# A change to a kernel

A Trainium2 kernel in raw Bass. Each change is traced through the code before it is run; then its result is given, and at the end why.

## The inputs

The reference program's inputs, by name, type and shape:

~~~text
x: float32 [128, 128, 256]
adj: bool [128, 128, 128]
L0_gnn_Wq: float32 [256, 256]
L0_gnn_Wk: float32 [256, 256]
L0_gnn_Wv: float32 [256, 256]
L0_gnn_Wo: float32 [256, 256]
L0_gnn_bo: float32 [256]
L1_gnn_Wq: float32 [256, 256]
L1_gnn_Wk: float32 [256, 256]
L1_gnn_Wv: float32 [256, 256]
L1_gnn_Wo: float32 [256, 256]
L1_gnn_bo: float32 [256]
L2_gnn_Wq: float32 [256, 256]
L2_gnn_Wk: float32 [256, 256]
L2_gnn_Wv: float32 [256, 256]
L2_gnn_Wo: float32 [256, 256]
L2_gnn_bo: float32 [256]
L3_gnn_map_w: float32 [256, 256]
L3_gnn_map_b: float32 [256]
L3_gnn_q_w: float32 [256, 256]
L3_gnn_q_b: float32 [256]
L3_gnn_k_w: float32 [256, 256]
L3_gnn_k_b: float32 [256]
L3_gnn_gcn_map_w: float32 [256, 256]
L3_gnn_gcn_map_b: float32 [256]
L3_gnn_gcn_W: float32 [32, 32]
~~~

## The kernel

This version passes the check below. Parts that the changes do not touch are left out, as marked.

~~~python
from contextlib import ExitStack
import concourse.bass as bass
from concourse import mybir
F32 = mybir.dt.float32
F32R = mybir.dt.float32r
BF16 = mybir.dt.bfloat16
U8 = mybir.dt.uint8
I32 = mybir.dt.int32
ALU = mybir.AluOpType
ACT = mybir.ActivationFunctionType
AX_X = mybir.AxisListType.X
P = 128
STREAMS = 2
GB = 2
MASKED = 2.0 ** 100
LN_EPS = 1e-5
HI, LO = 0, 1
SPLIT_PRODUCTS = [(HI, HI), (HI, LO), (LO, HI)]
def build(nc, x, adj, attn_w, attn_bo, gcn_w, gcn_cols, gcn_tail, out):
    B, N, D = x.shape
    LAYERS = attn_w.shape[0]
    H, DH = 4, 64
    GH, DK = 8, 32
    DC = D // P
    NT = B // (GB * STREAMS)
    GF = GB * D
    THRESHOLD = 0.1
    GSCALE = float(DK) ** -0.5
    NORM2_MIN = 1e-16
    assert N == P and DC == 2 and H * DH == D and GH * DK == D
    WQ, WK, WV, WO = range(4)
    WM, WMQ, WMK, WG = range(4)
    RAW_MT, RAW_M, RAW_QT, RAW_KT = range(4)
    with ExitStack() as ctx:
        def sb(name, shape, dt=F32):
            return ctx.enter_context(nc.sbuf_tensor(name, shape, dt))
        def sem(name):
            return ctx.enter_context(nc.semaphore(name))
        def sems(name):
            return [sem(f"{name}{s}") for s in range(STREAMS)]
# ... lines 41 to 44 left out
        ident = sb("ident", [P, P])
        ident_bf = sb("ident_bf", [P, P], BF16)
# ... lines 47 to 52 left out
        def per_stream(name, shape, dt=F32):
            return [sb(f"{name}{s}", shape, dt) for s in range(STREAMS)]
        stage = per_stream("stage", [P, GB, D])
# ... lines 56 to 58 left out
        xt = [[sb(f"xt_hi{s}", [P, DC, GB * N], F32R), sb(f"xt_lo{s}", [P, DC, GB * N], F32R)]
              for s in range(STREAMS)]
        ot = [[sb(f"ot_hi{s}", [P, DC, GB * N], F32R), sb(f"ot_lo{s}", [P, DC, GB * N], F32R)]
              for s in range(STREAMS)]
        qt = per_stream("qt", [P, DC, GB * N])
        kt = per_stream("kt", [P, DC, GB * N])
        v_rows = per_stream("v_rows", [P, GF])
        probs_all = sb("probs_all", [P, STREAMS, GB * H * N])
        probs_t_all = sb("probs_t_all", [P, STREAMS, 2, GB * H * N])
# ... lines 68 to 70 left out
        mask_raw = [mask_words[s][:].bitcast(U8) for s in range(STREAMS)]
        mask_add = per_stream("mask_add", [P, GB, N], BF16)
        neg_max = per_stream("neg_max", [P, 8])
        row_sum = per_stream("row_sum", [P, GB, GH])
# ... lines 75 to 80 left out
        mean_var = per_stream("mean_var", [P, GB, 2])
        log_var = per_stream("log_var", [P, GB])
        rstd = per_stream("rstd", [P, GB])
        RG = 2
        probs = [probs_all[:, s].rearrange("p (b h j) -> p b h j", b=GB, h=H) for s in range(STREAMS)]
        gates_t = [[probs_t_all[:, s, half].rearrange("p (b h i) -> p b h i", b=GB, h=H) for half in range(2)]
                   for s in range(STREAMS)]
        probs_t = [gates_t[s][0] for s in range(STREAMS)]
        flat = {name: [v[s][:].rearrange("p c n -> p (c n)") for s in range(STREAMS)]
                for name, v in (("m", m_rows), ("sq", square), ("q", qt), ("k", kt))}
        psum = [ctx.enter_context(nc.psum_tensor(f"psum{s}", [P, 4, 512], F32)) for s in range(STREAMS)]
        SC0, SC1, WK0, WK1 = range(4)
        x_mid = nc.dram_tensor("x_mid", [B, N, D], F32, kind="Internal").ap()
        FREED, FULL = 1, 2
        loaded = sems("loaded")
        mask_loaded = sems("mask_loaded")
        kept = sems("kept")
        stored = sems("stored")
        const_ready = sem("const_ready")
        ones_ready = sem("ones_ready")
        raw_loaded = sem("raw_loaded")
        bias_loaded = sem("bias_loaded")
        w_hi_ready = sem("w_hi_ready")
        w_split = sem("w_split")
        wo_split = sem("wo_split")
        mask_ready = sems("mask_ready")
        x_keep_ready = sems("x_keep_ready")
        xt_psum = sems("xt_psum")
        xt_hi_ready, xt_lo_ready = sems("xt_hi_ready"), sems("xt_lo_ready")
        q_psum, k_psum, v_psum = sems("q_psum"), sems("k_psum"), sems("v_psum")
        v_ready = sems("v_ready")
        scores_psum = sems("scores_psum")
        q_ready, k_ready = sems("q_ready"), sems("k_ready")
        max_ready = [sems(f"max{b}_ready") for b in range(GB)]
        exp_ready = [sems(f"exp{b}_ready") for b in range(GB)]
        rcp_ready = [sems(f"rcp{b}_ready") for b in range(GB)]
        probs_ready = [sems(f"probs{b}_ready") for b in range(GB)]
        pt_psum = [sems(f"pt{b}_psum") for b in range(GB)]
        pt_ready = [sems(f"pt{b}_ready") for b in range(GB)]
        o_psum = sems("o_psum")
        ot_hi_ready, ot_lo_ready = sems("ot_hi_ready"), sems("ot_lo_ready")
        wo_psum = sems("wo_psum")
        y_ready = sems("y_ready")
        bn_ready, mv_ready = sems("bn_ready"), sems("mv_ready")
        log_ready, rstd_ready = sems("log_ready"), sems("rstd_ready")
        x_done = sems("x_done")
        graph_raw_loaded = sem("graph_raw_loaded")
        gb_wide_ready = sem("gb_wide_ready")
        fused_psum, fused_hi_ready, fused_ready = sem("fused_psum"), sem("fused_hi_ready"), sem("fused_ready")
# ... lines 130 to 142 left out
        ATTN_ITS = LAYERS * NT
        block = ctx.enter_context(nc.Block())
        def graphs(t, s):
            return bass.ds(t * (STREAMS * GB) + s * GB, GB)
        def credit(eng, *families):
            for family in families:
                for one in family:
                    eng.sem_inc(one, 1)
        @block.sync
        def _(sp):
            for s in range(STREAMS):
                sp.sem_inc(stored[s], 16)
            def load(t, it, s, source):
                sp.wait_ge(xt_psum[s], it + FREED)
                sp.wait_ge(x_keep_ready[s], it + FREED)
                if source is x_mid:
                    sp.wait_ge(stored[s], (it - NT) * 16 + 32)
                sp.dma_start(stage[s][:], source[graphs(t, s), :, :].rearrange("b n d -> n b d")) \
                  .then_inc(loaded[s], 16)
                sp.wait_ge(mask_ready[s], it + FREED)
                sp.dma_start(mask_words[s][:], adj[graphs(t, s), :, :].rearrange("b i j -> i b j")) \
                  .then_inc(mask_loaded[s], 16)
            def store(t, it, s, target):
                sp.wait_ge(x_done[s], it + FULL)
                sp.wait_ge(stored[s], it * 16 + 16)
                sp.dma_start(target[graphs(t, s), :, :].rearrange("b n d -> n b d"),
                             x_new[s][:].rearrange("p (b d) -> p b d", b=GB)).then_inc(stored[s], 16)
            def load_raw(layer):
                if not isinstance(layer, int) or layer > 0:
                    sp.wait_ge(wo_split, layer)
                sp.dma_start(raw_w[:], attn_w[bass.ds(layer, 1)].rearrange("l m (c p) o -> p (l m) c o", p=P)) \
                  .then_inc(raw_loaded, 16)
            def load_bias(layer):
                for s in range(STREAMS):
                    sp.wait_ge(x_keep_ready[s], layer * NT + FREED)
                sp.dma_start(bias_rows[:], attn_bo[bass.ds(layer, 1)].rearrange("l p o -> p (l o)")) \
                  .then_inc(bias_loaded, 16)
            def store_both(layer, t):
                for s in range(STREAMS):
                    store(t, layer * NT + t, s, x_mid)
# ... lines 183 to 198 left out
            def load_graph_weights():
                sp.wait_ge(wo_split, LAYERS)
                sp.dma_start(raw_w[:], gcn_w[0:4].rearrange("m (c p) o -> p m c o", p=P)).then_inc(graph_raw_loaded, 16)
                sp.dma_start(raw_g[:], gcn_w[4].rearrange("(c p) o -> p c o", p=P)).then_inc(graph_raw_loaded, 16)
                sp.dma_start(cols[:], gcn_cols).then_inc(graph_raw_loaded, 16)
                sp.wait_ge(const_ready, 9)
                for r in range(P // DK):
                    sp.dma_start(tail_w[r * DK:(r + 1) * DK, r * DK:(r + 1) * DK], gcn_tail) \
                      .then_inc(graph_raw_loaded, 16)
# ... lines 208 to 212 left out
            def graph_load(t, s):
                sp.wait_ge(xt_psum[s], ATTN_ITS + t + FREED)
                sp.wait_ge(x_keep_ready[s], ATTN_ITS + FREED)
                sp.wait_ge(stored[s], (ATTN_ITS - NT + t) * 16 + 32)
                sp.dma_start(stage[s][:], x_mid[graphs(t, s), :, :].rearrange("b n d -> n b d")).then_inc(loaded[s], 16)
                sp.wait_ge(keep_ready[s], t + FREED)
                sp.wait_ge(mask_ready[s], ATTN_ITS + t + FREED)
                sp.dma_start(mask_words[s][:], adj[graphs(t, s), :, :].rearrange("b i j -> i b j")) \
                  .then_inc(mask_loaded[s], 16)
            def load_keep(t, s):
                sp.wait_ge(y_ready[s], ATTN_ITS + t + FREED)
                sp.dma_start(x_keep[s][:].rearrange("p (b d) -> p b d", b=GB),
                             x_mid[graphs(t, s), :, :].rearrange("b n d -> n b d")).then_inc(kept[s], 16)
# ... lines 226 to 245 left out
        def _(pool):
            credit(pool, mask_ready, x_keep_ready, keep_ready, x_done)
            pool.memset(ident[:], 0.0).then_inc(const_ready, 1)
            pool.wait_ge(const_ready, 1)
            pool.affine_select(out=ident[:], in_=ident[:], compare_op=ALU.not_equal, fill=1.0, base=0,
                               pattern=[[-1, P]], channel_multiplier=1).then_inc(const_ready, 1)
            pool.wait_ge(const_ready, 2)
            pool.tensor_copy(ident_bf[:], ident[:]).then_inc(const_ready, 1)
            pool.memset(tail_w[:], 0.0).then_inc(const_ready, 1)
            pool.memset(head_ones[:], 0.0).then_inc(const_ready, 1)
            pool.wait_ge(const_ready, 5)
            for r in range(P // DK):
                pool.memset(head_ones[r * DK:(r + 1) * DK, r * DK:(r + 1) * DK], 1.0).then_inc(const_ready, 1)
                pool.wait_ge(const_ready, 6 + r)
            def mask_term(it, s):
                landed, freed = it * 16 + 16, it + FREED
                pool.compute_val(landed)
                pool.compute_val(freed)
                pool.wait_ge(const_ready, 9)
                pool.wait_ge(mask_loaded[s], landed)
                pool.wait_ge(scores_psum[s], freed)
                pool.tensor_scalar(mask_add[s][:], mask_raw[s], -1.0, MASKED, ALU.add, ALU.mult) \
                    .then_inc(mask_ready[s], 1)
            def add_bias(it, s, layer):
                pool.wait_ge(bias_loaded, layer * 16 + 16)
                pool.wait_ge(loaded[s], it * 16 + 16)
                pool.wait_ge(y_ready[s], it + FREED)
                pool.tensor_tensor(x_keep[s][:].rearrange("p (b f) -> p b f", b=GB), stage[s][:],
                                   bias_rows[:].unsqueeze(1).to_broadcast([P, GB, D]), ALU.add) \
                    .then_inc(x_keep_ready[s], 1)
            def norm_rows(it, s):
                full, unstored = it + FULL, it * 16 + 16
                pool.compute_val(full)
                pool.compute_val(unstored)
                pool.wait_ge(const_ready, 9)
                pool.wait_ge(rstd_ready[s], full)
                pool.wait_ge(stored[s], unstored)
                for b in range(GB):
                    last = pool.tensor_scalar(x_new[s][:, b * D:(b + 1) * D], y_sum[s][:, b * D:(b + 1) * D],
                                              mean_var[s][:, b, 0:1], rstd[s][:, b:b + 1], ALU.subtract, ALU.mult)
                last.then_inc(x_done[s], 1)
            def attention(before, now, nxt, next_layer):
                for s, other, summed in ((0, 1, before), (1, 0, now)):
                    if nxt is not None:
                        mask_term(nxt, s)
                    if summed is not None:
                        norm_rows(summed, other)
                    if nxt is not None:
                        add_bias(nxt, s, next_layer)
# ... lines 295 to 307 left out
            def graph_masks(t, s):
                landed, summed, added = t * 16 + (ATTN_ITS * 16 + 16), t + (ATTN_ITS + FREED), t * 2 + FREED
                for count in (landed, summed, added):
                    pool.compute_val(count)
                pool.wait_ge(const_ready, 9)
                pool.wait_ge(mask_loaded[s], landed)
                pool.wait_ge(y_ready[s], summed)
# ... lines 315 to 320 left out
            def graph(now, nxt):
                for s in range(STREAMS):
                    if nxt is not None:
                        graph_masks(nxt, s)
                    if now is not None:
                        norm_rows(ATTN_ITS + now, s)
# ... lines 327 to 331 left out
        def _(pe):
            credit(pe, xt_psum, v_psum, scores_psum, *pt_psum, o_psum, wo_psum, g_pair_psum, *gt_psum)
            credit(pe, q_psum, k_psum, m_psum, ss_psum, g_out_psum, out_rows_psum)
            def split_product(dst, left, right):
                n = len(SPLIT_PRODUCTS) * DC
                for i, (a, b) in enumerate(SPLIT_PRODUCTS):
                    for c in range(DC):
                        k = i * DC + c
                        last = pe.matmul(dst, left[a](c), right[b](c), start=(k == 0), stop=(k == n - 1))
                return last
            def transpose_rows(s, bank, rows):
                for b in range(GB):
                    for c in range(DC):
                        o = c * GB * N + b * N
                        last = pe.transpose(psum[s][:, bank, o:o + N], rows[:, b, c * P:(c + 1) * P], ident[:])
                return last
            def project_t(s, bank, slot):
                for m in range(DC):
                    last = split_product(
                        psum[s][:, bank, m * GB * N:(m + 1) * GB * N],
                        [lambda c, w=w: w[:, slot, c, m * P:(m + 1) * P] for w in w_part],
                        [lambda c, v=v: v[:, c, :] for v in xt[s]])
                return last
            def project_rows(s, bank, left, slot):
                for b in range(GB):
                    last = split_product(
                        psum[s][:, bank, b * D:(b + 1) * D],
                        [lambda c, v=v: v[:, c, b * N:(b + 1) * N] for v in left],
                        [lambda c, w=w: w[:, slot, c, :] for w in w_part])
                return last
            def transpose_x(it, s):
                pe.wait_ge(loaded[s], it * 16 + 16)
                transpose_rows(s, SC1, stage[s]).then_inc(xt_psum[s], 1)
            def project_qk(it, s, layer):
                pe.wait_ge(w_split, layer + 1)
                pe.wait_ge(xt_hi_ready[s], it + FULL)
                pe.wait_ge(xt_lo_ready[s], it + FULL)
                project_t(s, WK1, WQ).then_inc(q_psum[s], 1)
                project_t(s, WK0, WK).then_inc(k_psum[s], 1)
            def project_v(it, s):
                pe.wait_ge(ot_hi_ready[s], it + FREED)
                pe.wait_ge(ot_lo_ready[s], it + FREED)
                project_rows(s, SC0, xt[s], WV).then_inc(v_psum[s], 1)
            def scores(it, s):
                pe.wait_ge(mask_ready[s], it + FULL)
                pe.wait_ge(q_ready[s], it + FULL)
                pe.wait_ge(k_ready[s], it + FULL)
                pe.wait_ge(v_ready[s], it + FULL)
                pe.wait_ge(y_ready[s], it + FREED)
                for r in range(RG):
                    pe.matmul(psum[s][:, SC0 + r, :].rearrange("p (c b j) -> p c b j", c=DC, b=GB), ident_bf[:],
                              mask_add[s][:].unsqueeze(1).to_broadcast([P, DC, GB, N]), start=True, stop=True)
                for c in range(DC):
                    for b in range(GB):
                        o = (c * GB + b) * N
                        for r in range(RG):
                            rows = slice(r * DH, (r + 1) * DH)
                            last = pe.matmul(psum[s][:, SC0 + r, o:o + N], qt[s][rows, c, b * N:(b + 1) * N],
                                             kt[s][rows, c, b * N:(b + 1) * N],
                                             start=False, stop=True, skip_group_check=True)
                last.then_inc(scores_psum[s], 1)
            def transpose_probs(it, s):
                for b in range(GB):
                    pe.wait_ge(probs_ready[b][s], it + FULL)
                    for h in range(H):
                        last = pe.transpose(psum[s][:, WK0 + b, h * N:(h + 1) * N], probs[s][:, b, h, :], ident[:])
                    last.then_inc(pt_psum[b][s], 1)
            def weighted_values(it, s):
                for r in range(RG):
                    pe.wait_ge(pt_ready[r][s], it + FULL)
                for c in range(DC):
                    for b in range(GB):
                        o = (c * GB + b) * N
                        for r in range(RG):
                            v = b * D + (c * RG + r) * DH
                            last = pe.matmul(psum[s][r * DH:(r + 1) * DH, SC0, o:o + N], v_rows[s][:, v:v + DH],
                                             probs_t[s][:, r, c * GB + b, :], start=True, stop=True)
                last.then_inc(o_psum[s], 1)
            def project_out(it, s, layer):
                pe.wait_ge(wo_split, layer + 1)
                pe.wait_ge(ot_hi_ready[s], it + FULL)
                pe.wait_ge(ot_lo_ready[s], it + FULL)
                project_rows(s, SC1, ot[s], WO).then_inc(wo_psum[s], 1)
            def attention(now, nxt, layer, next_layer):
                for s, other, ending in ((0, 1, now), (1, 0, nxt)):
                    if nxt is not None:
                        transpose_x(nxt, s)
                    if ending is not None:
                        scores(ending, other)
                    if now is not None:
                        weighted_values(now, s)
                    if nxt is not None:
                        project_qk(nxt, s, next_layer)
                    if now is not None:
                        project_out(now, s, layer)
                    if nxt is not None:
                        project_v(nxt, s)
                    if ending is not None:
                        transpose_probs(ending, other)
            def fuse_weights():
                bank = psum[0]
                pe.wait_ge(graph_raw_loaded, 16 * 7)
                pe.wait_ge(gb_wide_ready, 1)
                for i in range(2):
                    for m in range(DC):
                        for c in range(DC):
                            pe.matmul(bank[:, i, m * D:(m + 1) * D], raw_w[:, RAW_M, c, m * P:(m + 1) * P],
                                      raw_w[:, RAW_QT + i, c, :], start=(c == 0), stop=(c == DC - 1))
                for m in range(DC):
                    for c in range(DC):
                        o = m * D + c * P
                        pe.matmul(bank[:, 2, o:o + P], raw_g[:, c, m * P:(m + 1) * P], tail_w[:], start=True, stop=True)
                for i in range(2):
                    for m in range(DC):
                        for c in range(DC):
                            pe.matmul(bank[:, 3, i * DC + m:i * DC + m + 1], raw_w[:, RAW_QT + i, c, m * P:(m + 1) * P],
                                      cols[:, 0, c:c + 1], start=(c == 0), stop=(c == DC - 1))
                for c in range(DC):
                    last = pe.matmul(bank[:, 3, P + c * P:P + (c + 1) * P], gb_wide[:, c, :], tail_w[:],
                                     start=True, stop=True)
                last.then_inc(fused_psum, 1)
            def graph_transpose_x(t, s):
                pe.wait_ge(loaded[s], (ATTN_ITS + t) * 16 + 16)
                transpose_rows(s, 3, stage[s]).then_inc(xt_psum[s], 1)
            def graph_project_m(t, s):
                pe.wait_ge(xt_hi_ready[s], ATTN_ITS + t + FULL)
                pe.wait_ge(xt_lo_ready[s], ATTN_ITS + t + FULL)
                project_t(s, 3, WM).then_inc(m_psum[s], 1)
            def graph_project_q(t, s):
                project_t(s, 0, WMQ).then_inc(q_psum[s], 1)
            def graph_project_k(t, s):
                project_t(s, 1, WMK).then_inc(k_psum[s], 1)
            def square_sums(t, s):
                pe.wait_ge(scaled_ready[s], t + FREED)
                pe.wait_ge(sq_ready[s], t + FULL)
                for c in range(DC):
                    last = pe.matmul(psum[s][:, 2, c * GB * N:(c + 1) * GB * N], head_ones[:], square[s][:, c, :],
                                     start=True, stop=True)
                last.then_inc(ss_psum[s], 1)
            def graph_values(t, s):
                pe.wait_ge(m_ready[s], t + FULL)
                project_rows(s, 3, xt[s], WG).then_inc(v_psum[s], 1)
            def graph_pairs(t, s, half):
                if half == 0:
                    pe.wait_ge(mask_ready[s], ATTN_ITS + t + FULL)
                    pe.wait_ge(q_ready[s], ATTN_ITS + t + FULL)
                    pe.wait_ge(k_ready[s], ATTN_ITS + t + FULL)
                    pe.wait_ge(n_ready[s], t + FULL)
                    pe.wait_ge(v_ready[s], ATTN_ITS + t + FULL)
                else:
                    for p in range(2):
# ... lines 483 to 492 left out
                last.then_inc(g_pair_psum[s], 1)
            def transpose_gates(t, s, half, p):
                pe.wait_ge(gate_ready[p][s], t * 2 + half + FULL)
                for i in range(4):
                    last = pe.transpose(psum[s][:, p, i * N:(i + 1) * N], probs[s][:, p, i, :], ident[:])
                last.then_inc(gt_psum[p][s], 1)
            def gated_values(t, s):
                for p in range(2):
                    pe.wait_ge(gt_ready[p][s], t * 2 + 1 + FULL)
                for half in range(2):
                    for b in range(GB):
                        for r in range(4):
                            p, q = divmod(r, 2)
                            v = b * D + (4 * half + r) * DK
                            o = (half * GB + b) * N
                            last = pe.matmul(psum[s][r * DK:(r + 1) * DK, 2, o:o + N], v_rows[s][:, v:v + DK],
                                             gates_t[s][half][:, p, q * GB + b, :], start=True, stop=True)
                last.then_inc(g_out_psum[s], 1)
            def transpose_out(t, s):
                pe.wait_ge(out_t_ready[s], t + FULL)
                for b in range(GB):
                    for c in range(DC):
                        o = b * D + c * P
                        last = pe.transpose(psum[s][:, 2, o:o + P], out_t[s][:, c, b * N:(b + 1) * N], ident[:])
                last.then_inc(out_rows_psum[s], 1)
            def graph(now, nxt):
                for s, other, ending in ((0, 1, now), (1, 0, nxt)):
# ... lines 520 to 543 left out
                    if nxt is not None:
                        graph_project_q(nxt, s)
                        graph_values(nxt, s)
            pe.wait_ge(const_ready, 9)
            attention(None, 0, 0, 0)
            attention(0, 1, 0, 0)
            with pe.Fori(0, LAYERS - 1) as layer:
                first, after = layer * NT, layer * NT + NT
                with pe.Fori(1, NT - 1) as t:
                    attention(first + t, first + t + 1, layer, layer)
                attention(after - 1, after, layer, layer + 1)
                attention(after, after + 1, layer + 1, layer + 1)
            first = (LAYERS - 1) * NT
            with pe.Fori(1, NT - 1) as t:
                attention(first + t, first + t + 1, LAYERS - 1, LAYERS - 1)
            attention(ATTN_ITS - 1, None, LAYERS - 1, None)
            for s in range(STREAMS):
# ... lines 561 to 564 left out
            with pe.Fori(0, NT - 1) as t:
                graph(t, t + 1)
            graph(NT - 1, None)
        @block.scalar
        def _(act):
            credit(act, xt_hi_ready, v_ready, *exp_ready, pt_ready[1], ot_hi_ready, log_ready, rstd_ready,
                   m_ready, sq_ready, ss_log_ready, inv_norm_ready, out_t_ready, q_ready, gt_ready[1])
            def split_hi(it, s, bank):
                act.wait_ge(xt_psum[s], it + FULL)
                act.wait_ge(v_psum[s], it + FREED)
                act.activation(xt[s][HI][:].rearrange("p c n -> p (c n)"), psum[s][:, bank, :], ACT.Copy) \
                   .then_inc(xt_hi_ready[s], 1)
            def q_out(it, s):
                act.wait_ge(q_psum[s], it + FULL)
                act.wait_ge(scores_psum[s], it + FREED)
                act.activation(flat["q"][s], psum[s][:, WK1, :], ACT.Copy, scale=float(DH) ** -0.5) \
                   .then_inc(q_ready[s], 1)
            def v_out(it, s):
                act.wait_ge(v_psum[s], it + FULL)
                act.wait_ge(o_psum[s], it + FREED)
                act.activation(v_rows[s][:], psum[s][:, SC0, :], ACT.Copy).then_inc(v_ready[s], 1)
            def exps(it, s, b):
                act.wait_ge(max_ready[b][s], it + FULL)
                act.wait_ge(pt_psum[b][s], it + FREED)
                for h in range(H):
                    last = act.activation(probs[s][:, b, h, :], psum[s][:, SC0 + b, h * N:(h + 1) * N], ACT.Exp,
                                          bias=neg_max[s][:, b * H + h:b * H + h + 1],
                                          accum_out=row_sum[s][:, b, h:h + 1])
                last.then_inc(exp_ready[b][s], 1)
            def pt1(it, s):
                act.wait_ge(pt_psum[1][s], it + FULL)
                act.activation(probs_t[s][:, 1].rearrange("p h i -> p (h i)"), psum[s][:, WK1, :], ACT.Copy) \
                   .then_inc(pt_ready[1][s], 1)
            def ot_hi(it, s):
                act.wait_ge(o_psum[s], it + FULL)
                act.wait_ge(wo_psum[s], it + FREED)
                act.activation(ot[s][HI][:].rearrange("p c n -> p (c n)"), psum[s][:, SC0, :], ACT.Copy) \
                   .then_inc(ot_hi_ready[s], 1)
            def rstd_of(it, s):
                act.wait_ge(mv_ready[s], it + FULL)
                act.activation(log_var[s][:], mean_var[s][:, :, 1], ACT.Ln, bias=eps_col[:, 0:1]) \
                   .then_inc(log_ready[s], 1)
                act.wait_ge(log_ready[s], it + FULL)
                act.activation(rstd[s][:], log_var[s][:], ACT.Exp, scale=-0.5).then_inc(rstd_ready[s], 1)
            def attention(before, now, nxt):
                for s, other, ending, summed in ((0, 1, now, before), (1, 0, nxt, now)):
                    if now is not None:
                        pt1(now, s)
                    if nxt is not None:
                        split_hi(nxt, s, SC1)
                    if ending is not None:
                        exps(ending, other, 0)
                    if now is not None:
                        ot_hi(now, s)
                    if ending is not None:
                        exps(ending, other, 1)
                    if nxt is not None:
                        q_out(nxt, s)
                    if summed is not None:
                        rstd_of(summed, other)
                    if nxt is not None:
                        v_out(nxt, s)
            def m_out(t, s):
                act.wait_ge(m_psum[s], t + FULL)
                act.wait_ge(g_pair_psum[s], t * 2 + FREED)
                for c in range(DC):
                    last = act.activation(m_rows[s][:, c, :], psum[s][:, 3, c * GB * N:(c + 1) * GB * N], ACT.Identity,
                                          bias=cols[:, 0, c:c + 1])
                last.then_inc(m_ready[s], 1)
            def m_square(t, s):
                act.wait_ge(m_ready[s], t + FULL)
                act.wait_ge(n_ready[s], t + FREED)
                act.activation(flat["sq"][s], flat["m"][s], ACT.Square).then_inc(sq_ready[s], 1)
            def graph_q(t, s):
                act.wait_ge(q_psum[s], ATTN_ITS + t + FULL)
                act.wait_ge(g_pair_psum[s], t * 2 + FREED)
                for c in range(DC):
                    last = act.activation(qt[s][:, c, :], psum[s][:, 0, c * GB * N:(c + 1) * GB * N], ACT.Identity,
                                          bias=fused_b[:, 0, c:c + 1])
                last.then_inc(q_ready[s], 1)
            def graph_k(t, s):
                act.wait_ge(k_psum[s], ATTN_ITS + t + FULL)
                act.wait_ge(g_pair_psum[s], t * 2 + FREED)
                for c in range(DC):
                    last = act.activation(kt[s][:, c, :], psum[s][:, 1, c * GB * N:(c + 1) * GB * N], ACT.Identity,
                                          bias=fused_b[:, 1, c:c + 1])
                last.then_inc(k_ready[s], 1)
            def inverse_norms(t, s):
                act.wait_ge(ss_ready[s], t + FULL)
                act.activation(flat["sq"][s], flat["sq"][s], ACT.Ln).then_inc(ss_log_ready[s], 1)
                act.wait_ge(ss_log_ready[s], t + FULL)
                act.activation(flat["sq"][s], flat["sq"][s], ACT.Exp, scale=-0.5).then_inc(inv_norm_ready[s], 1)
            def graph_exps(t, s, half, p):
                act.wait_ge(max_ready[p][s], ATTN_ITS + t * 2 + half + FULL)
                if half == 0:
                    act.wait_ge(y_ready[s], ATTN_ITS + t + FREED)
                else:
                    act.wait_ge(gt_psum[p][s], t * 2 + half + FREED)
                for q in range(2):
                    for b in range(GB):
# ... lines 665 to 668 left out
                    last.then_inc(exp_ready[p][s], 1)
            def gt1(t, s, half):
                act.wait_ge(gt_psum[1][s], t * 2 + half + FULL)
                act.activation(gates_t[s][half][:, 1].rearrange("p r i -> p (r i)"), psum[s][:, 1, :], ACT.Copy) \
                   .then_inc(gt_ready[1][s], 1)
            def out_copy(t, s):
                act.wait_ge(g_out_psum[s], t + FULL)
                act.wait_ge(out_rows_psum[s], t + FREED)
                act.activation(out_t[s][:].rearrange("p c n -> p (c n)"), psum[s][:, 2, :], ACT.Copy) \
                   .then_inc(out_t_ready[s], 1)
# ... lines 679 to 709 left out
            with act.Fori(0, LAYERS - 1) as layer:
                first, after = layer * NT, layer * NT + NT
                with act.Fori(1, NT - 1) as t:
                    attention(first + t - 1, first + t, first + t + 1)
                attention(after - 2, after - 1, after)
                attention(after - 1, after, after + 1)
            first = (LAYERS - 1) * NT
            with act.Fori(1, NT - 1) as t:
                attention(first + t - 1, first + t, first + t + 1)
            attention(ATTN_ITS - 2, ATTN_ITS - 1, None)
            rstd_of(ATTN_ITS - 1, 1)
            act.wait_ge(graph_raw_loaded, 16 * 7)
            graph(None, 0)
            with act.Fori(0, NT - 1) as t:
                graph(t, t + 1)
            graph(NT - 1, None)
        @block.vector
        def _(dve):
            credit(dve, xt_lo_ready, *max_ready, *rcp_ready, *probs_ready, pt_ready[0], ot_lo_ready, y_ready, bn_ready,
                   mv_ready, ss_ready, n_ready, k_ready, *gate_ready, gt_ready[0], scale_step, scaled_ready)
            def split_lo(it, s, bank):
                dve.wait_ge(xt_hi_ready[s], it + FULL)
                dve.tensor_tensor(xt[s][LO][:].rearrange("p c n -> p (c n)"), psum[s][:, bank, :],
                                  xt[s][HI][:].rearrange("p c n -> p (c n)").bitcast(F32), ALU.subtract) \
                   .then_inc(xt_lo_ready[s], 1)
            def k_out(it, s):
                dve.wait_ge(k_psum[s], it + FULL)
                dve.wait_ge(scores_psum[s], it + FREED)
                dve.tensor_copy(flat["k"][s], psum[s][:, WK0, :]).then_inc(k_ready[s], 1)
            def maxima(it, s, b):
                dve.wait_ge(scores_psum[s], it + FULL)
                dve.wait_ge(exp_ready[b][s], it + FREED)
                dve.tensor_reduce(neg_max[s][:, b * H:(b + 1) * H],
                                  psum[s][:, SC0 + b, :].rearrange("p (h j) -> p h j", h=H),
                                  AX_X, ALU.max, negate=True).then_inc(max_ready[b][s], 1)
            def normalise(it, s, b):
                r = rcp[s][:, b * H:(b + 1) * H]
                dve.wait_ge(exp_ready[b][s], it + FULL)
                dve.reciprocal(r, row_sum[s][:, b, 0:H]).then_inc(rcp_ready[b][s], 1)
                dve.wait_ge(rcp_ready[b][s], it + FULL)
                dve.tensor_tensor(probs[s][:, b], probs[s][:, b], r.unsqueeze(2).to_broadcast([P, H, N]), ALU.mult) \
                   .then_inc(probs_ready[b][s], 1)
            def pt0(it, s):
                dve.wait_ge(pt_psum[0][s], it + FULL)
                dve.tensor_copy(probs_t[s][:, 0].rearrange("p h i -> p (h i)"), psum[s][:, WK0, :]) \
                   .then_inc(pt_ready[0][s], 1)
            def ot_lo(it, s):
                dve.wait_ge(ot_hi_ready[s], it + FULL)
                dve.tensor_tensor(ot[s][LO][:].rearrange("p c n -> p (c n)"), psum[s][:, SC0, :],
                                  ot[s][HI][:].rearrange("p c n -> p (c n)").bitcast(F32), ALU.subtract) \
                   .then_inc(ot_lo_ready[s], 1)
            def residual(it, s):
                dve.wait_ge(wo_psum[s], it + FULL)
                dve.wait_ge(x_keep_ready[s], it + FULL)
                dve.wait_ge(x_done[s], it + FREED)
                dve.tensor_tensor(y_sum[s][:], psum[s][:, SC1, :], x_keep[s][:], ALU.add).then_inc(y_ready[s], 1)
            def statistics(it, s):
                dve.wait_ge(y_ready[s], it + FULL)
                for b in range(GB):
                    last = dve.bn_stats(bn[s][:, b, :], y_sum[s][:, b * D:(b + 1) * D])
                last.then_inc(bn_ready[s], 1)
                dve.wait_ge(ones_ready, 1)
                dve.wait_ge(bn_ready[s], it + FULL)
                for b in range(GB):
                    last = dve.bn_aggr(mean_var[s][:, b, :], bn[s][:, b, :])
                last.then_inc(mv_ready[s], 1)
            def attention(before, now, nxt):
                for s, other, ending, summed in ((0, 1, now, before), (1, 0, nxt, now)):
                    if now is not None:
                        pt0(now, s)
                    if nxt is not None:
                        split_lo(nxt, s, SC1)
                    if ending is not None:
                        maxima(ending, other, 0)
                        maxima(ending, other, 1)
                    if summed is not None:
                        statistics(summed, other)
                    if ending is not None:
                        normalise(ending, other, 0)
                    if now is not None:
                        ot_lo(now, s)
                    if ending is not None:
                        normalise(ending, other, 1)
                    if nxt is not None:
# ... lines 794 to 796 left out
            def split_weights(slots, count, done):
                hi = w_part[HI][:, slots].rearrange("p m c o -> p (m c o)")
                lo = w_part[LO][:, slots].rearrange("p m c o -> p (m c o)")
                raw = raw_w[:, slots].rearrange("p m c o -> p (m c o)")
                dve.tensor_copy(hi, raw).then_inc(w_hi_ready, 1)
                dve.wait_ge(w_hi_ready, count)
                dve.tensor_tensor(lo, raw, hi.bitcast(F32), ALU.subtract).then_inc(done, 1)
            def split_qkv(layer):
                dve.wait_ge(raw_loaded, layer * 16 + 16)
                for s in range(STREAMS):
                    dve.wait_ge(v_psum[s], layer * NT + FREED)
                split_weights(slice(WQ, WO), layer * 2 + 1, w_split)
            def split_out(layer):
                for s in range(STREAMS):
                    dve.wait_ge(wo_psum[s], layer * NT + FREED)
                split_weights(slice(WO, WO + 1), layer * 2 + 2, wo_split)
            def split_fused():
# ... lines 814 to 817 left out
                dve.tensor_scalar(flat_w[HI][:, WMQ, :], bank[:, 0, :], GSCALE, None, ALU.mult)
                dve.tensor_copy(flat_w[HI][:, WMK:WG + 1, :], bank[:, 1:3, :]).then_inc(fused_hi_ready, 1)
                for c in range(DC):
                    dve.tensor_scalar(fused_b[:, 0, c:c + 1], bank[:, 3, c:c + 1], cols[:, 1, c:c + 1], GSCALE,
# ... lines 822 to 829 left out
                dve.tensor_tensor(flat_w[LO][:, WMK:WG + 1, :], bank[:, 1:3, :],
                                  flat_w[HI][:, WMK:WG + 1, :].bitcast(F32), ALU.subtract).then_inc(fused_ready, 1)
                dve.wait_ge(fused_ready, 1)
            def norm_guard(t, s):
                dve.wait_ge(ss_psum[s], t + FULL)
                dve.tensor_scalar(flat["sq"][s], psum[s][:, 2, :], NORM2_MIN, None, ALU.max).then_inc(ss_ready[s], 1)
            def normalised(t, s):
                dve.wait_ge(inv_norm_ready[s], t + FULL)
                dve.tensor_tensor(flat["m"][s], flat["m"][s], flat["sq"][s], ALU.mult).then_inc(n_ready[s], 1)
            def graph_v(t, s):
                dve.wait_ge(v_psum[s], ATTN_ITS + t + FULL)
                dve.wait_ge(g_out_psum[s], t + FREED)
                dve.tensor_tensor(v_rows[s][:].rearrange("p (b f) -> p b f", b=GB),
                                  psum[s][:, 3, :].rearrange("p (b f) -> p b f", b=GB),
                                  bias_rows[:].unsqueeze(1).to_broadcast([P, GB, D]), ALU.add).then_inc(v_ready[s], 1)
            def graph_maxima(t, s, half, p):
                dve.wait_ge(g_pair_psum[s], t * 2 + half + FULL)
                dve.wait_ge(exp_ready[p][s], ATTN_ITS + (t * 2 + half) * 2 + FREED)
                dve.tensor_reduce(neg_max[s][:, p * 4:(p + 1) * 4].rearrange("p (q b) -> p q b", q=2),
                                  psum[s][:, 2 * p:2 * p + 2, 0:GB * N].rearrange("p q (b j) -> p q b j", b=GB),
                                  AX_X, ALU.max, negate=True).then_inc(max_ready[p][s], 1)
            def gate(t, s, half, p):
                for q in range(2):
                    dve.wait_ge(exp_ready[p][s], ATTN_ITS + (t * 2 + half) * 2 + q + FULL)
                    for b in range(GB):
                        i, h, o = q * GB + b, 4 * half + 2 * p + q, (GB + b) * N
                        last = dve.scalar_tensor_tensor(probs[s][:, p, i, :], psum[s][:, 2 * p + q, o:o + N], THRESHOLD,
                                                        probs[s][:, p, i, :], ALU.is_gt, ALU.mult,
                                                        accum_out=gate_sum[s][:, b, h:h + 1])
                last.then_inc(gate_ready[p][s], 1)
            def gt0(t, s, half):
                dve.wait_ge(gt_psum[0][s], t * 2 + half + FULL)
                dve.tensor_copy(gates_t[s][half][:, 0].rearrange("p r i -> p (r i)"), psum[s][:, 0, :]) \
                   .then_inc(gt_ready[0][s], 1)
            def output_scale(t, s):
                for b in range(GB):
                    dve.wait_ge(gate_ready[b][s], t * 2 + 1 + FULL)
                dve.tensor_tensor(total[s][:], gate_sum[s][:].rearrange("p b h -> p (b h)"),
                                  row_sum[s][:].rearrange("p b h -> p (b h)"), ALU.add).then_inc(scale_step[s], 1)
                dve.wait_ge(scale_step[s], t * 3 + FULL)
                dve.reciprocal(rcp[s][:], total[s][:]).then_inc(scale_step[s], 1)
                dve.wait_ge(scale_step[s], t * 3 + 1 + FULL)
                dve.wait_ge(keep_ready[s], t + FULL)
                dve.tensor_tensor(total[s][:].rearrange("p (b h) -> p b h", b=GB),
                                  rcp[s][:].rearrange("p (b h) -> p b h", b=GB),
                                  keep[s][:].to_broadcast([P, GB, GH]), ALU.mult).then_inc(scale_step[s], 1)
            def output_rows(t, s):
                scaled = probs_all[:, s, 0:GF]
                dve.wait_ge(scale_step[s], t * 3 + 2 + FULL)
                dve.wait_ge(out_rows_psum[s], t + FULL)
                dve.tensor_tensor(scaled.rearrange("p (h d) -> p h d", d=DK),
                                  psum[s][:, 2, :].rearrange("p (h d) -> p h d", d=DK),
                                  total[s][:].unsqueeze(2).to_broadcast([P, GB * GH, DK]), ALU.mult) \
                   .then_inc(scaled_ready[s], 1)
            def output_sum(t, s):
                scaled = probs_all[:, s, 0:GF]
                dve.wait_ge(scaled_ready[s], t + FULL)
                dve.wait_ge(kept[s], t * 16 + 16)
                dve.wait_ge(x_done[s], ATTN_ITS + t + FREED)
                dve.scalar_tensor_tensor(y_sum[s][:], scaled, 0.0, x_keep[s][:], ALU.max, ALU.add) \
                   .then_inc(y_ready[s], 1)
# ... lines 891 to 955 left out
def kernel(x, adj, **w):
# ... lines 957 to 959 left out
    def arr(name):
        return np.asarray(w[name])
    x = np.ascontiguousarray(np.asarray(x))
    D = x.shape[2]
    P = 128
# ... lines 965 to 977 left out
    args = [nc.dram_tensor(f"in_{n}", a.shape, mybir.dt.from_np(a.dtype), kind="ExternalInput").ap()
            for n, a in arrays.items()]
    out = nc.dram_tensor("out", x.shape, F32, kind="ExternalOutput").ap()
# ... lines 981 to 984 left out
~~~

## The check

Each version is built for the chip and then run in the instruction-level simulator with its race detector on. The run must end, and the outputs must be finite and agree with the reference within bounds. A version can fail by a data race, a semaphore race, a deadlock, NaN or inf, wrong values, a read of memory that it has not written, or a refusal by the build. The simulator fills memory that was never written with NaN and refuses most reads of bytes that still belong to an earlier tile.

## Change 1, to the kernel above

~~~diff
--- before.py
+++ after.py
@@ -90,6 +90,9 @@
                 for name, v in (("m", m_rows), ("sq", square), ("q", qt), ("k", kt))}
         psum = [ctx.enter_context(nc.psum_tensor(f"psum{s}", [P, 4, 512], F32)) for s in range(STREAMS)]
         SC0, SC1, WK0, WK1 = range(4)
+        HP = P // 2
+        def halves(flat_ap):
+            return flat_ap.rearrange("p (g a i) -> p a g i", a=2, i=HP)
         x_mid = nc.dram_tensor("x_mid", [B, N, D], F32, kind="Internal").ap()
         FREED, FULL = 1, 2
         loaded = sems("loaded")
@@ -114,6 +117,7 @@
         max_ready = [sems(f"max{b}_ready") for b in range(GB)]
         exp_ready = [sems(f"exp{b}_ready") for b in range(GB)]
         rcp_ready = [sems(f"rcp{b}_ready") for b in range(GB)]
+        x_seen, probs_seen = sems("x_seen"), sems("probs_seen")
         probs_ready = [sems(f"probs{b}_ready") for b in range(GB)]
         pt_psum = [sems(f"pt{b}_psum") for b in range(GB)]
         pt_ready = [sems(f"pt{b}_ready") for b in range(GB)]
@@ -359,28 +363,37 @@
                         [lambda c, v=v: v[:, c, b * N:(b + 1) * N] for v in left],
                         [lambda c, w=w: w[:, slot, c, :] for w in w_part])
                 return last
+            def transpose_half(s, bank, o, rows, a):
+                half = slice(a * HP, (a + 1) * HP)
+                return pe.transpose(psum[s][:, bank + a, o * HP:(o + 1) * HP], rows[half], ident[half, half])
             def transpose_x(it, s):
                 pe.wait_ge(loaded[s], it * 16 + 16)
-                transpose_rows(s, SC1, stage[s]).then_inc(xt_psum[s], 1)
+                pe.sem_inc(x_seen[s], 1)
+                for b in range(GB):
+                    for c in range(DC):
+                        for a in range(2):
+                            last = transpose_half(s, SC0, c * GB + b, stage[s][:, b, c * P:(c + 1) * P], a)
+                last.then_inc(xt_psum[s], 1)
             def project_qk(it, s, layer):
                 pe.wait_ge(w_split, layer + 1)
                 pe.wait_ge(xt_hi_ready[s], it + FULL)
                 pe.wait_ge(xt_lo_ready[s], it + FULL)
                 project_t(s, WK1, WQ).then_inc(q_psum[s], 1)
-                project_t(s, WK0, WK).then_inc(k_psum[s], 1)
+                project_t(s, SC0, WK).then_inc(k_psum[s], 1)
             def project_v(it, s):
                 pe.wait_ge(ot_hi_ready[s], it + FREED)
                 pe.wait_ge(ot_lo_ready[s], it + FREED)
-                project_rows(s, SC0, xt[s], WV).then_inc(v_psum[s], 1)
-            def scores(it, s):
+                project_rows(s, WK0, xt[s], WV).then_inc(v_psum[s], 1)
+            def score_masks(it, s):
                 pe.wait_ge(mask_ready[s], it + FULL)
-                pe.wait_ge(q_ready[s], it + FULL)
                 pe.wait_ge(k_ready[s], it + FULL)
-                pe.wait_ge(v_ready[s], it + FULL)
                 pe.wait_ge(y_ready[s], it + FREED)
                 for r in range(RG):
                     pe.matmul(psum[s][:, SC0 + r, :].rearrange("p (c b j) -> p c b j", c=DC, b=GB), ident_bf[:],
                               mask_add[s][:].unsqueeze(1).to_broadcast([P, DC, GB, N]), start=True, stop=True)
+            def scores(it, s):
+                pe.wait_ge(q_ready[s], it + FULL)
+                pe.wait_ge(v_ready[s], it + FULL)
                 for c in range(DC):
                     for b in range(GB):
                         o = (c * GB + b) * N
@@ -391,11 +404,13 @@
                                              start=False, stop=True, skip_group_check=True)
                 last.then_inc(scores_psum[s], 1)
             def transpose_probs(it, s):
-                for b in range(GB):
-                    pe.wait_ge(probs_ready[b][s], it + FULL)
+                for r in range(RG):
+                    pe.wait_ge(probs_ready[r][s], it + FULL)
+                    pe.sem_inc(probs_seen[s], 1)
                     for h in range(H):
-                        last = pe.transpose(psum[s][:, WK0 + b, h * N:(h + 1) * N], probs[s][:, b, h, :], ident[:])
-                    last.then_inc(pt_psum[b][s], 1)
+                        last = [transpose_half(s, WK0, r * H + h, probs[s][:, r, h, :], a) for a in range(2)]
+                for a in range(2):
+                    last[a].then_inc(pt_psum[a][s], 1)
             def weighted_values(it, s):
                 for r in range(RG):
                     pe.wait_ge(pt_ready[r][s], it + FULL)
@@ -404,7 +419,7 @@
                         o = (c * GB + b) * N
                         for r in range(RG):
                             v = b * D + (c * RG + r) * DH
-                            last = pe.matmul(psum[s][r * DH:(r + 1) * DH, SC0, o:o + N], v_rows[s][:, v:v + DH],
+                            last = pe.matmul(psum[s][r * DH:(r + 1) * DH, WK0, o:o + N], v_rows[s][:, v:v + DH],
                                              probs_t[s][:, r, c * GB + b, :], start=True, stop=True)
                 last.then_inc(o_psum[s], 1)
             def project_out(it, s, layer):
@@ -426,6 +441,7 @@
                         project_out(now, s, layer)
                     if nxt is not None:
                         project_v(nxt, s)
+                        score_masks(nxt, s)
                     if ending is not None:
                         transpose_probs(ending, other)
             def fuse_weights():
@@ -574,6 +590,12 @@
                 act.wait_ge(v_psum[s], it + FREED)
                 act.activation(xt[s][HI][:].rearrange("p c n -> p (c n)"), psum[s][:, bank, :], ACT.Copy) \
                    .then_inc(xt_hi_ready[s], 1)
+            def split_halves_hi(it, s):
+                act.wait_ge(xt_psum[s], it + FULL)
+                act.wait_ge(v_psum[s], it + FREED)
+                act.activation(halves(xt[s][HI][:].rearrange("p c n -> p (c n)")),
+                               psum[s][:, SC0:SC0 + 2, 0:GB * P].rearrange("p a (g i) -> p a g i", i=HP), ACT.Copy) \
+                   .then_inc(xt_hi_ready[s], 1)
             def q_out(it, s):
                 act.wait_ge(q_psum[s], it + FULL)
                 act.wait_ge(scores_psum[s], it + FREED)
@@ -582,10 +604,10 @@
             def v_out(it, s):
                 act.wait_ge(v_psum[s], it + FULL)
                 act.wait_ge(o_psum[s], it + FREED)
-                act.activation(v_rows[s][:], psum[s][:, SC0, :], ACT.Copy).then_inc(v_ready[s], 1)
+                act.activation(v_rows[s][:], psum[s][:, WK0, :], ACT.Copy).then_inc(v_ready[s], 1)
             def exps(it, s, b):
                 act.wait_ge(max_ready[b][s], it + FULL)
-                act.wait_ge(pt_psum[b][s], it + FREED)
+                act.wait_ge(pt_psum[1][s], it + FREED)
                 for h in range(H):
                     last = act.activation(probs[s][:, b, h, :], psum[s][:, SC0 + b, h * N:(h + 1) * N], ACT.Exp,
                                           bias=neg_max[s][:, b * H + h:b * H + h + 1],
@@ -593,12 +615,13 @@
                 last.then_inc(exp_ready[b][s], 1)
             def pt1(it, s):
                 act.wait_ge(pt_psum[1][s], it + FULL)
-                act.activation(probs_t[s][:, 1].rearrange("p h i -> p (h i)"), psum[s][:, WK1, :], ACT.Copy) \
+                act.activation(halves(probs_t_all[:, s, 0])[:, 1], psum[s][:, WK1, :].rearrange("p (g i) -> p g i", i=HP),
+                               ACT.Copy) \
                    .then_inc(pt_ready[1][s], 1)
             def ot_hi(it, s):
                 act.wait_ge(o_psum[s], it + FULL)
                 act.wait_ge(wo_psum[s], it + FREED)
-                act.activation(ot[s][HI][:].rearrange("p c n -> p (c n)"), psum[s][:, SC0, :], ACT.Copy) \
+                act.activation(ot[s][HI][:].rearrange("p c n -> p (c n)"), psum[s][:, WK0, :], ACT.Copy) \
                    .then_inc(ot_hi_ready[s], 1)
             def rstd_of(it, s):
                 act.wait_ge(mv_ready[s], it + FULL)
@@ -611,7 +634,7 @@
                     if now is not None:
                         pt1(now, s)
                     if nxt is not None:
-                        split_hi(nxt, s, SC1)
+                        split_halves_hi(nxt, s)
                     if ending is not None:
                         exps(ending, other, 0)
                     if now is not None:
@@ -732,10 +755,16 @@
                 dve.tensor_tensor(xt[s][LO][:].rearrange("p c n -> p (c n)"), psum[s][:, bank, :],
                                   xt[s][HI][:].rearrange("p c n -> p (c n)").bitcast(F32), ALU.subtract) \
                    .then_inc(xt_lo_ready[s], 1)
+            def split_halves_lo(it, s):
+                dve.wait_ge(xt_hi_ready[s], it + FULL)
+                dve.tensor_tensor(halves(xt[s][LO][:].rearrange("p c n -> p (c n)")),
+                                  psum[s][:, SC0:SC0 + 2, 0:GB * P].rearrange("p a (g i) -> p a g i", i=HP),
+                                  halves(xt[s][HI][:].rearrange("p c n -> p (c n)")).bitcast(F32), ALU.subtract) \
+                   .then_inc(xt_lo_ready[s], 1)
             def k_out(it, s):
                 dve.wait_ge(k_psum[s], it + FULL)
                 dve.wait_ge(scores_psum[s], it + FREED)
-                dve.tensor_copy(flat["k"][s], psum[s][:, WK0, :]).then_inc(k_ready[s], 1)
+                dve.tensor_copy(flat["k"][s], psum[s][:, SC0, :]).then_inc(k_ready[s], 1)
             def maxima(it, s, b):
                 dve.wait_ge(scores_psum[s], it + FULL)
                 dve.wait_ge(exp_ready[b][s], it + FREED)
@@ -751,11 +780,11 @@
                    .then_inc(probs_ready[b][s], 1)
             def pt0(it, s):
                 dve.wait_ge(pt_psum[0][s], it + FULL)
-                dve.tensor_copy(probs_t[s][:, 0].rearrange("p h i -> p (h i)"), psum[s][:, WK0, :]) \
+                dve.tensor_copy(halves(probs_t_all[:, s, 0])[:, 0], psum[s][:, WK0, :].rearrange("p (g i) -> p g i", i=HP)) \
                    .then_inc(pt_ready[0][s], 1)
             def ot_lo(it, s):
                 dve.wait_ge(ot_hi_ready[s], it + FULL)
-                dve.tensor_tensor(ot[s][LO][:].rearrange("p c n -> p (c n)"), psum[s][:, SC0, :],
+                dve.tensor_tensor(ot[s][LO][:].rearrange("p c n -> p (c n)"), psum[s][:, WK0, :],
                                   ot[s][HI][:].rearrange("p c n -> p (c n)").bitcast(F32), ALU.subtract) \
                    .then_inc(ot_lo_ready[s], 1)
             def residual(it, s):
@@ -778,7 +807,7 @@
                     if now is not None:
                         pt0(now, s)
                     if nxt is not None:
-                        split_lo(nxt, s, SC1)
+                        split_halves_lo(nxt, s)
                     if ending is not None:
                         maxima(ending, other, 0)
                         maxima(ending, other, 1)
~~~

### Trace

1. Hunks in order.
 - Helper `halves` and `HP = 64`: views `(g a i)` as `a g i`.
 - Semaphores `x_seen`, `probs_seen`: incremented on PE, with no printed wait.
 - `transpose_half` writes bank `bank + a` from partitions a*64 to a*64+63.
 - `transpose_x`: banks SC0 and SC1 (0, 1), columns 0 to 255, where it had SC1 only.
 - K moves from WK0 (2) to SC0; V moves from SC0 to WK0.
 - `scores` is split: `score_masks` takes the mask matmuls and three waits, called after `project_v(nxt, s)`.
 - `transpose_probs`: half a goes to WK0 + a.
 - Weighted values move to WK0.
 - ACT: `split_halves_hi`, `v_out`/`ot_hi` on WK0, `exps` waits on `pt_psum[1]`, `pt1` writes half 1.
 - DVE: `split_halves_lo`, `k_out` on SC0, `pt0` writes half 0, `ot_lo` on WK0.

2. Index check for x. `transpose_half(s, SC0, c * GB + b, ...)` writes columns o*64 to o*64+63, o = 0..3, which is 256 columns. The reader takes `psum[s][:, SC0:SC0 + 2, 0:GB * P]`, GB*P = 256, so every column read is written. `halves` on 512 columns gives g = 4, and (a, g, i) lands at g*128 + a*64 + i. With g = c*2+b this is c*256 + b*128 + row, the old layout of `xt`. For o = 3, a = 1: columns 448 to 511, correct. The low part uses the same view for input, subtrahend and output.

3. Index check for the probabilities. g = r*4 + h runs 0..7, so columns reach 8*64 = 512, one full bank. The target `halves(probs_t_all[:, s, 0])` has 1024 columns and g = 8, position g*128 + a*64 + i = r*512 + h*128 + a*64 + i. `weighted_values` reads `probs_t[s][:, r, c * GB + b, :]`, exactly that. `pt0` and `pt1` write interleaved 64-element runs, disjoint in bytes, and together cover all 1024; `weighted_values` waits for both.

4. Operand legality. The transpose input is [64, 128] at partition 0 or 64 and the identity is `ident[half, half]`, 64x64 on the same partitions, an identity block on the diagonal. The output is [128, 64] fp32 in PSUM. The new VectorE operands have up to three free dimensions (a, g, i). The Trainium skill on SBUF says the partition count is carried separately from the step/count pairs, and its DVE page gives `tensor_tensor` three 3-D patterns, so three free dimensions fit. Only one VectorE input is in PSUM. ScalarE reads two banks in one access pattern; the skill's errata page allows several banks in one instruction.

5. Do two row tiles meet in one bank? The PSUM page makes that a collision. Half 0 always writes SC0 or WK0, half 1 always SC1 or WK1; `scores` likewise sends rows 0-63 to SC0 and 64-127 to SC1. Back-to-back `scores(n,0)` and later `transpose_x(n+1,0)` keep the same row tile per bank. Masks, projections and weighted values use all 128 rows. No pair is found.

6. Is one increment on the last half enough? `xt_psum` rises on the a = 1 transpose only, and `exps` waits on `pt_psum[1]` for probabilities read by both halves. The Trainium skill on TensorE says matmuls complete in program order even across tiles, so the last issued covers all. `pt_psum[0]` is on the final a = 0 transpose, which covers all of WK0 for `pt0`; PE may then still write WK1, another bank.

7. PE order for stream 0 in a middle trip, n = now: `transpose_x(n+1)` SC0/SC1, `weighted_values(n)` WK0, Q(n+1) WK1, K(n+1) SC0, `project_out(n)` SC1, V(n+1) WK0, masks(n+1) SC0/SC1, then in the second half `scores(n+1)`, `transpose_probs(n+1)` WK0/WK1.
 - SC0/SC1 at the transposes: were the maxima and exps of n finished? `transpose_probs(n)` waited on both `probs_ready`, which follow both `exp_ready`, which follow `max_ready`. Closed.
 - WK0 at weighted values: pt0's read is closed by `pt_ready[0]`; v_out(n)'s read by `v_ready` in `scores(n)`.
 - Q into WK1: pt1's read closed by `pt_ready[1]`. K into SC0 and the output into SC1: the split reads are closed by `xt_hi_ready`/`xt_lo_ready`.
 - V into WK0: `ot_hi_ready`, `ot_lo_ready` at it + FREED.

8. Masks issued early. For n+1 the bank SC0 was last read by `k_out(n+1)`, closed by `k_ready[s], it + FULL`. SC1 was last read by `residual(n)`, closed by `y_ready[s], it + FREED`. Between masks and scores of stream 0, PE issues `transpose_probs(n,1)` and `transpose_x(n+1,1)`, both in `psum[1]`; for stream 1, only `psum[0]` work. The `has_written` bits set by `start=True` therefore stand when `start=False` adds. `mask_add` is overwritten only after `scores_psum` of that iteration, later than the mask matmul.

9. `scores` now starts with row-tiled matmuls directly after its waits, without the full-row masks. Could the r = 1 matmul run before q is ready? `q_ready` is waited before `v_ready`, and ACT runs `q_out` before `v_out`. The skill allows weight loads ahead of matmuls, but matmuls themselves stay in order. `k_ready` was waited before the masks. The `v_ready` wait protects WK0, next written in `transpose_probs`, which comes after. Closed for the matmuls; how the detector treats a hoisted weight load is the remaining doubt.

10. Deadlock from the earlier waits. `score_masks(nxt,0)` needs y(now,0): `wo_psum(now,0)` is already issued, and `x_done(before,0)` comes from Pool's previous trip. It needs mask(nxt,0): Pool's first act in the trip, requiring `scores(now,0)`, issued earlier. For stream 1, mask(nxt,1) follows `add_bias(nxt,0)`, which needs y(now,0); y(now,1) needs `x_done(before,1)`, produced after ACT's `rstd_of(before,1)`. None of these needs `transpose_probs(nxt,0)`, the instruction behind the new wait. The call order of `k_out` and `residual` is partly left out in DVE's `attention`. In SP, the mask DMA follows the stage DMA inside `load`, behind a wait on `mask_ready[s]` at it + FREED, and `transpose_x` already needs that stage DMA.

11. Boundary trips. `attention(None, 0, ...)`: masks(0,0), then scores(0,0) in the second half, then masks(0,1); scores(0,1) comes in the next call. Each iteration 0 to ATTN_ITS-1 is `nxt` once, so masks and scores pair. With nxt = None no masks are issued. `FREED` = 1 is met by the credits at it = 0. At the graph phase the last open reader is `residual` on SC1, the same bank as before; `transpose_rows`, `split_hi` and `split_lo` keep their bank argument. The waits before `fuse_weights` are left out.

12. New semaphores: `x_seen` and `probs_seen` add four, and nobody waits on them, so no wait can be met wrongly.

13. Weighing: no printed line yields a fault. The riskiest new access is the early mask write into SC0/SC1, closed by `pe.wait_ge(k_ready[s], it + FULL)` and `pe.wait_ge(y_ready[s], it + FREED)`; next is the half-bank reading after one increment, closed by in-order matmul completion. The forecast is a pass, with a data race around row-tiled transposes as the leftover risk.

Verdict before the run: it passes the check (chance of passing: 80 in 100).

### Result

The version passed the check. It also gave the right result on a Trainium2 chip.

## Why change 1 passed

A near version failed with a data race:

~~~text
PsumBankConflict: PSUM bank conflict (core 0): PE WRITE(psum0) and the earlier PE WRITE(psum0) both use PSUM bank 0, partitions 0-31, and nothing orders them: the earlier instruction is PE instruction #53 and engine PE is only synchronized with PE instructions through #44. PSUM collision: two Tensor Engine matmuls from different row tiles (stationary operands at SBUF partitions 0 and 64, tiling mode 64x128) write the same PSUM bank quadrant (partitions 0-127 and 0-127) without ordering. The PE array runs different row tiles of one tiling mode concurrently; on trn2 this is NRT error 1004 (PSUM_COLLISION) at 4 or more fp32 columns per matmul and silently wrong sums at 1-2 columns.
[cut]
~~~

From that version to this one (the hunks that bear on the fault; 3 others are left out):

~~~diff
--- before.py
+++ after.py
@@ -384,17 +385,14 @@
                 pe.wait_ge(ot_lo_ready[s], it + FREED)
                 project_rows(s, WK0, xt[s], WV).then_inc(v_psum[s], 1)
+            def score_masks(it, s):
+                pe.wait_ge(mask_ready[s], it + FULL)
+                pe.wait_ge(k_ready[s], it + FULL)
+                pe.wait_ge(y_ready[s], it + FREED)
+                for r in range(RG):
+                    pe.matmul(psum[s][:, SC0 + r, :].rearrange("p (c b j) -> p c b j", c=DC, b=GB), ident_bf[:],
+                              mask_add[s][:].unsqueeze(1).to_broadcast([P, DC, GB, N]), start=True, stop=True)
             def scores(it, s):
-                pe.wait_ge(mask_ready[s], it + FULL)
                 pe.wait_ge(q_ready[s], it + FULL)
-                pe.wait_ge(k_ready[s], it + FULL)
                 pe.wait_ge(v_ready[s], it + FULL)
-                pe.wait_ge(y_ready[s], it + FREED)
-                for first in range(2):
-                    for r in range(RG):
-                        a = r if first == 0 else 1 - r
-                        half = slice(a * HP, (a + 1) * HP)
-                        pe.matmul(psum[s][:, SC0 + r, :].rearrange("p (c b j) -> p c b j", c=DC, b=GB), ident_bf[half, :],
-                                  mask_add[s][half].unsqueeze(1).to_broadcast([HP, DC, GB, N]),
-                                  start=(first == 0), stop=True, skip_group_check=True)
                 for c in range(DC):
                     for b in range(GB):
@@ -444,4 +442,5 @@
                     if nxt is not None:
                         project_v(nxt, s)
+                        score_masks(nxt, s)
                     if ending is not None:
                         transpose_probs(ending, other)
~~~

The easiest place to break is a pair of 64-row matmuls that write one PSUM bank from different row tiles. The PSUM page and the message both state the rule: different row tiles of one tiling mode may run concurrently, and program order does not keep their writes to one bank apart.

The near version fed the mask through `ident_bf[half, :]` and `mask_add[s][half]`, with `a = r if first == 0 else 1 - r`. Bank `SC0 + r` therefore received one matmul from partition 0 and one from partition 64. For `psum0` bank 0, these are a = 0 and then a = 1, both over 128 output partitions. That fits the message: stationary operands at partitions 0 and 64, mode 64x128, synchronized only through #44. The exact pair is likely, because the message does not name the lines. The crossed half could also meet the following 64-row score matmul in its bank.

Here `score_masks` passes full `ident_bf[:]` and `mask_add[s][:]`, so no mask is a row tile. The remaining 64-row writes keep one tile per bank: `bank + a` in `transpose_half`, and `SC0 + r` with `rows = slice(r * DH, (r + 1) * DH)` in `scores`. Issuing the masks after `project_v` is safe because `k_ready` and `y_ready` close the last reads of the two score banks.

The trace in hindsight. The forecast was right. Step 5 decided it: half 0 stays in SC0 or WK0, half 1 in SC1 or WK1, and masks use all 128 rows. Steps 7 and 8 close the bank reuse and the early masks. Step 5 treats full-row masks in a clause, although that is the property the near version lacked. Step 10 leans on DVE's partly left-out `attention`, and step 11 leaves the waits before `fuse_weights` open. The simulator pass settles the doubt in step 9 about the detector and hoisted weight loads for this order, and shows no deadlock in the run. The chip gave the right result as well.

To carry over. When matmuls or transposes are cut into 64-row tiles, list for each PSUM bank the start partition of every operand that writes it. Two different row tiles of one tiling mode in one PSUM bank quadrant with no wait or explicit drain between them collide, even on one engine and even when they are meant to accumulate.
